# A change to a kernel

A Trainium2 kernel in Tile. Each change is traced through the code before it is run; then its result is given, and at the end why.

## The inputs

From the reference program:

~~~python
kernel_name = 'mk_sandwich_d2_jaxref_r4_773f9b'
~~~

The reference program's inputs, by name, type and shape:

~~~text
L0_attn_hidden_states: float32 [4, 512, 512]
L0_attn_in_proj_w: float32 [1024, 512]
L0_attn_gate_proj_w: float32 [1024, 512]
L0_attn_out_proj_w: float32 [512, 1024]
L0_attn_conv_weight: float32 [1024, 4]
L0_attn_conv_bias: float32 [1024]
L0_attn_dt_w: float32 [16, 64]
L0_attn_dt_b: float32 [16]
L0_attn_A_log: float32 [16, 64]
L0_attn_B: float32 [16, 64]
L0_attn_C: float32 [16, 64]
L0_attn_D: float32 [16, 64]
L0_ffn_gate_weight: float32 [8, 512]
L0_ffn_gate_up_weights: float32 [8, 704, 512]
L0_ffn_down_weights: float32 [8, 512, 352]
L0_ffn_shared_gate_up: float32 [1408, 512]
L0_ffn_shared_down: float32 [512, 704]
L1_attn_Wq: float32 [512, 2048]
L1_attn_Wk: float32 [512, 2048]
L1_attn_Wv: float32 [512, 2048]
L1_attn_Wa: float32 [512, 16]
L1_attn_ba: float32 [16]
L1_attn_Wb: float32 [512, 16]
L1_attn_bb: float32 [16]
L1_attn_Wg: float32 [512, 2048]
L1_attn_Wo: float32 [2048, 512]
L1_attn_qcw: float32 [2048, 4]
L1_attn_qcb: float32 [2048]
L1_attn_kcw: float32 [2048, 4]
L1_attn_kcb: float32 [2048]
L1_attn_vcw: float32 [2048, 4]
L1_attn_vcb: float32 [2048]
L1_attn_ln_w: float32 [128]
L1_attn_ln_b: float32 [128]
L1_ffn_switch_w: float32 [8, 262144]
L1_ffn_switch_b: float32 [8]
L1_ffn_w1: float32 [8, 32, 32]
L1_ffn_b1: float32 [8, 32]
L1_ffn_w2: float32 [8, 32, 32]
L1_ffn_b2: float32 [8, 32]
L1_ffn_w3: float32 [512, 512]
L1_ffn_b3: float32 [512]
~~~

## The kernel

This version passes the check below. Parts that the changes do not touch are left out, as marked.

~~~python
from contextlib import ExitStack
import numpy as np
import concourse.bass as bass
import concourse.tile as tile
from concourse import mybir
from concourse._compat import with_exitstack
F32 = mybir.dt.float32
I32 = mybir.dt.int32
U32 = mybir.dt.uint32
AF = mybir.ActivationFunctionType
ALU = mybir.AluOpType
AX = mybir.AxisListType
ENGINES = [getattr(mybir.EngineType, n) for n in ("PE", "DVE", "Activation", "Pool", "SP")]
P = 128
B, S, D = 4, 512, 512
NT = B * S // P
TPB = S // P
KD = D // P
EPS = 1e-5
CI, H1 = 1024, 16
NCT = CI // P
E, F, NX = 8, 352, 10
FCH = [(0, 128), (128, 128), (256, 96)]
NG = (2 * B * S + E * (P - 1)) // P
H2, CP = 16, P + 1
NPAIR = H2 // 2
BK, NCG = 32, 4
NM = BK // NCG
NB = P // BK
CHUNKS = [(c, j) for c in range(TPB) for j in range(2)]
UNITS = 2 * TPB
E2, HD = 8, 32
def _constants():
    i = np.arange(P)
    eye = np.eye(P)
    parts = {"ident": eye, "center": eye - 1.0 / P}
    row, col = i[:, None], i[None, :]
    parts["unit"] = np.stack(
        [i[:, None] // BK + NCG * np.arange(NM) == n for n in range(BK)], axis=2
    ).reshape(P, -1)
    dpad = np.zeros((P, TPB, CP))
    dpad[i, :, i + 1] = 1.0
    parts["dpad"] = dpad.reshape(P, -1)
    parts["half"] = i[:, None] // HD % 2 == np.arange(2)
    parts["ones"] = np.ones((P, P))
    parts["key"] = np.broadcast_to(E - np.arange(E), (P, E))
    pad1 = np.zeros((P, TPB, CP))
    pad1[:, :, 0] = 1.0
    parts["pad1"] = pad1.reshape(P, -1)
    at, n = {}, 0
# ... lines 51 to 63 stand in the diff
        self.users, self.tile = [], None
    def __call__(self):
        if self.tile is None:
            self.tile = self.make()
        return self.tile
class Op:
    def __init__(self, engine, us, due, trace, after, slots, landing):
        self.engine, self.us, self.due, self.trace = engine, us, due, trace
# ... lines 72 to 78 stand in the diff
    def slot(self, pool, tag, shape, bufs, free=False):
        late = pool is self.late
        def make():
            return (pool[0] if late else pool).tile(list(shape), F32, tag=tag, name=tag, bufs=bufs)
        slot = Slot(make, tag, late)
        queue = self.tags.setdefault(tag, {"bufs": bufs, "order": [], "live": [], "free": free})
        queue["order"].append(slot)
        return slot
    def op(self, engine, us, due, trace, after=(), slots=(), landing=0.0):
        after = [o for o in after if o]
        if any(slot.late for slot in slots):
            after.append(self.opening)
        op = Op(engine, us, due, trace, after, list(slots), landing)
        for slot in op.slots:
            slot.users.append(op)
        self.ops.append(op)
        return op
    def start(self, op, clock):
        at = max(clock, op.ready)
        taken = {}
        for slot in op.slots:
# ... lines 100 to 121 left out
        first = 0
# ... lines 123 to 162 left out
    def trace(self):
        nc, last = self.tc.nc, {}
        for ins in nc.cur_bb.bb.instructions:
            last[ins.engine] = ins.name
        for op in self.sequence():
            known = len(nc.cur_bb.bb.instructions)
            for slot in op.slots:
                slot()
            op.trace()
            for ins in nc.cur_bb.bb.instructions[known:]:
                if ins.engine not in ENGINES:
                    continue
                if ins.engine in last:
                    self.tc.add_manual_dep(
                        ins,
                        last[ins.engine],
                        mybir.DependencyInfo(
                            mybir.DependencyClass.NoSync, mybir.DependencyReason.DATA
                        ),
                        reason="planned order",
                    )
                last[ins.engine] = ins.name
@with_exitstack
def network(ctx: ExitStack, tc: tile.TileContext, a: dict, out: bass.AP):
    nc = tc.nc
    glob = ctx.enter_context(tc.tile_pool(name="glob", bufs=1))
    small = ctx.enter_context(tc.tile_pool(name="small", bufs=4))
    psum = ctx.enter_context(tc.tile_pool(name="psum", bufs=1, space=bass.MemoryType.PSUM))
    dram = ctx.enter_context(tc.tile_pool(name="dram", bufs=2, space=bass.MemoryType.DRAM))
    def ps(tag, shape=(P, 512)):
        return psum.tile(list(shape), F32, tag=tag, name=tag, bufs={"mm": 3, "tr": 3, "sq": 2}[tag])
    x_in = a["x"].rearrange("(i p) d -> i p d", p=P)
    early = ctx.enter_context(ExitStack())
    xp = early.enter_context(tc.tile_pool(name="xp", bufs=1))
    x = [xp.tile([P, D], F32, tag=f"x{i}", name=f"x{i}") for i in range(NT)]
    for i in range(TPB):
# ... lines 199 to 206 stand in the diff
    ident, ones = c("ident"), c("ones")
    xg = dram.tile([NG * P, D], F32, tag="xg", name="xg", bufs=1)
    yg = dram.tile([NG * P, D], F32, tag="yg", name="yg", bufs=1)
    xs = [dram.tile([P, D], F32, tag=f"xs{i}", name=f"xs{i}", bufs=1) for i in range(NT)]
    ys = [dram.tile([P, D], F32, tag=f"ys{i}", name=f"ys{i}", bufs=1) for i in range(NT)]
    mhalf = glob.tile([P, 1], F32, tag="mhalf", name="mhalf")
# ... lines 213 to 215 left out
        mv = small.tile([P, n, 2], F32, tag=f"mv{tag}", name="mv")
        for j, src in enumerate(srcs):
            st = small.tile([P, 6], F32, tag="st", name="st")
            nc.vector.bn_stats(st, src)
            nc.vector.bn_aggr(mv[:, j, :], st)
        rs = small.tile([P, n], F32, tag=f"rs{tag}", name="rs")
# ... lines 222 to 229 left out
        tp = ps("tr")
# ... lines 231 to 233 left out
    def norm_transposed(pool, dst, b):
        tiles = [x[b * TPB + i] for i in range(TPB)]
        mv, rs = stats(tiles, EPS, "x")
        for i in range(TPB):
            xn = pool.tile([P, D], F32, tag="xn", name="xn", bufs=2)
            normalise(xn, tiles[i], mv, rs, i)
            transposed(dst, xn, i)
        return mv, rs
    def residual(pool, i, y):
        mv, rs = stats([y], EPS, "r")
        yn = pool.tile([P, D], F32, tag="xn", name="yn", bufs=2)
        normalise(yn, y, mv, rs, 0)
        nc.gpsimd.tensor_tensor(x[i], x[i], yn, ALU.add)
    def project(dst, w, xT, n=KD):
        for k in range(n):
            nc.tensor.matmul(dst, lhsT=w(k), rhs=xT[:, k, :], start=k == 0, stop=k == n - 1)
    def conv_silu(pool, dst, p, w, bias):
        cv = pool.tile([P, S], F32, tag="cv", name="cv", bufs=2)
        nc.scalar.activation(cv, p, AF.Identity, bias=bias, scale=w[:, 3:4])
        for j in range(1, 4):
            nc.vector.scalar_tensor_tensor(
                cv[:, j:], p[:, : S - j], w[:, 3 - j : 4 - j], cv[:, j:], ALU.mult, ALU.add
            )
        sg = pool.tile([P, S], F32, tag="sg", name="sg", bufs=2)
        nc.scalar.activation(sg, cv, AF.Sigmoid)
        nc.gpsimd.tensor_tensor(dst, cv, sg, ALU.mult)
    def top2(pool, logits, g):
        def t(tag, shape):
            return pool.tile(shape, F32, tag=tag, name=tag, bufs=1)
# ... lines 263 to 270 left out
        ri = t("t2r", [P, g])
        nc.vector.tensor_reduce(ri, e, AX.X, ALU.add)
        nc.vector.reciprocal(ri, ri)
        hots, cur = [], e
        for k in range(2):
# ... lines 276 to 282 left out
            hot = t(f"t2h{k}", [P, g, E])
            nc.vector.tensor_tensor(hot, kk, bc(km), ALU.is_equal)
            hots.append(hot)
            if k == 0:
                cur = t("t2c", [P, g, E])
# ... lines 288 to 298 stand in the diff
            for w, name in ((w_in, "w_in"), (w_gate, "w_gate")):
                src = a[name].rearrange("(k p) c -> p k c", p=P)
                for k in range(KD):
                    nc.scalar.dma_start(w[:, k, :], src[:, k, :])
            src = a["w_out"].rearrange("(k p) d -> p k d", p=P)
            for k in range(0, NCT, 2):
# ... lines 305 to 393 stand in the diff
        with (
            tc.tile_pool(name="w2", bufs=2) as wp,
            tc.tile_pool(name="s2", bufs=1) as sp,
            tc.tile_pool(name="e2", bufs=2) as ep,
# ... lines 398 to 425 left out
                        pg, pu = ps("mm"), ps("mm")
# ... lines 427 to 433 left out
                    pd = ps("tr")
# ... lines 435 to 449 left out
                xT = home.tile([P, KD, S], F32, tag="xT", name="xT")
                norms.append(norm_transposed(sp, xT, b))
                lg = ps("sq")[:, : TPB * E]
# ... lines 453 to 474 left out
            def t(tag, shape, dtype=F32):
                return sp.tile(shape, dtype, tag=tag, name=tag)
# ... lines 477 to 481 left out
            inside = ps("sq")[:, : NT * E]
            nc.tensor.matmul(inside, lhsT=before, rhs=flat, start=True, stop=True)
            totals = ps("sq")[:, : NT * E]
# ... lines 485 to 503 left out
            tiles = t("tiles", [P, E])
# ... lines 505 to 533 left out
                gate = glob.tile([P, NT], F32, tag=f"gate{k}", name="gate")
# ... lines 535 to 550 left out
                xn = sp.tile([P, D], F32, tag="xn", name="row", bufs=2)
# ... lines 552 to 571 left out
                p = ps("tr")
# ... lines 573 to 576 left out
                pg, pu = ps("mm")[:, :F], ps("mm")[:, :F]
# ... lines 578 to 588 left out
                p = ps("tr")
# ... lines 590 to 597 left out
                pd = ps("sq")
# ... lines 599 to 614 left out
    def upper_layer(first):
        with (
            tc.tile_pool(name="b3", bufs=1, reuse_waits="tile") as bp,
            tc.tile_pool(name="p3", bufs=1, reuse_waits="tile") as pl,
        ):
# ... lines 620 to 650 left out
            def slot(tag, shape, bufs):
                return plan.slot(pl, tag, shape, bufs)
# ... lines 653 to 658 left out
            def bank(tag):
                return plan.slot(psum, tag, (P, 512), {"mm": 3, "tr": 3, "sq": 2}[tag], free=True)
# ... lines 661 to 664 left out
            def mm(dst, lhsT, rhs, start=True, stop=True):
                nc.tensor.matmul(dst, lhsT=lhsT, rhs=rhs, start=start, stop=stop)
            def rstd(rs, v, eps):
                nc.gpsimd.tensor_scalar(rs, v, eps, None, ALU.add)
                nc.gpsimd.tensor_tensor(rs, rs, mhalf.to_broadcast(list(rs.shape)), ALU.pow)
            def row_stats(src, where, due, after, us=0.7):
                mv, rs = (plan.slot(pl, n, [P, w], 6, free=True) for n, w in (("mv", 2), ("rs", 1)))
                def aggregate():
                    st = small.tile([P, 6], F32, tag="st", name="st")
# ... lines 674 to 680 stand in the diff
                return op(
                    "DVE",
                    us,
                    due,
                    lambda: nc.vector.tensor_scalar(
                        dst(), src(), mv()[:, 0:1], rs(), ALU.subtract, ALU.mult
                    ),
                    [r, *after],
                    [mv, rs, *where],
                )
            def columns(dst, src, i, due, after):
                tp = bank("tr")
                def turn():
                    for k in range(KD):
                        nc.tensor.transpose(one(tp(), k), one(src(), k), ident)
# ... lines 696 to 707 left out
            def shared_last(due):
# ... lines 709 to 712 left out
                def product(p, w, k, rhs, due, after, slots, stop):
                    return op("PE", 0.88, due, lambda: mm(p(), w(), rhs(), k == 0, stop), after, slots)
# ... lines 715 to 777 left out
                def renew():
                    first["close"]()
                    plan.late.append(
                        ctx.enter_context(
                            tc.tile_pool(name="l3", bufs=1, side="right", reuse_waits="tile")
# ... lines 783 to 785 left out
            def begin(b, due):
                xT = plan.slot(pl, "xT3", [P, KD, S], 3, free=True)
                turned, stored[b] = [], []
                for i in range(TPB):
# ... lines 790 to 820 left out
                    ad = op(
# ... lines 822 to 824 left out
                        lambda xr=xr, yr=yr: nc.gpsimd.tensor_tensor(xr(), xr(), yr(), ALU.add),
# ... lines 826 to 904 left out
                def keep():
                    nc.sync.dma_start(dd()[0], al().rearrange("h c t -> h (c t)"))
                    nc.sync.dma_start(dd()[1], ga())
                kept = op("SP", 0.2, due, keep, [sc], [al, ga, dd], landing=3.0)
                return {"xT": xT, "turned": turned, "dd": dd, "kept": kept, "nb": nb, "scaled": scaled}
# ... lines 910 to 916 stand in the diff
                for k in range(KD):
                    ops.append(
                        op(
                            "PE",
# ... lines 921 to 930 left out
            def prepare(seq, h, blocks, due):
# ... lines 932 to 954 left out
                    [m, seq["nb"]],
                )
# ... lines 957 to 963 stand in the diff
                        (1, qk, lambda: qk()[:, 0, :]),
                        (0, qk, lambda: qk()[:, 1, :]),
                        (2, vT, lambda: vT()),
                    )
                ):
                    d = due + 0.1 * n
                    w, cv, sg = slot("wh", [P, KD * P], 5), slot("cv", [P, S], 2), slot("sg", [P, S], 2)
# ... lines 971 to 974 left out
                    last = op(
# ... lines 976 to 982 left out
                        [p, cv],
                    )
# ... lines 985 to 991 stand in the diff
                                p()[:, : S - t],
                                cw[:, j, h, 3 - t : 4 - t],
                                cv()[:, t:],
# ... lines 995 to 1020 left out
                for half in range(2):
# ... lines 1022 to 1052 left out
                    masked.append(op("DVE", 0.7, due + 0.2, mask, [*pe, sc], [p, lp, m]))
                def give():
                    for n in range(NB):
                        at = q[n]
# ... lines 1057 to 1063 stand in the diff
                hd["kq"] = []
                for j in range(2):
                    hd["kq"].append(
# ... lines 1067 to 1089 left out
                def turn():
                    for cc in range(TPB - 1):
                        nc.tensor.transpose(one(tp(), cc), one(qk()[:, 0, :], cc), ident)
# ... lines 1093 to 1108 left out
            def solve(pair, heads, blocks, yi, free, due):
                lb, xb = slot("lb", [P, BK, BK], 1), slot("xb", [P, NM, BK], 1)
                def take():
                    flat = blocks().rearrange("j c n i t -> (j c n) (i t)")
                    for g in range(NCG):
                        nc.sync.dma_start(
# ... lines 1115 to 1121 stand in the diff
                    0.45,
                    due,
                    lambda: nc.gpsimd.tensor_copy(
                        xb(), c("unit").rearrange("p (m t) -> p m t", m=NM)
# ... lines 1126 to 1129 left out
                for i in range(BK - 1):
# ... lines 1131 to 1145 left out
                    d = due + 0.4 * i / BK
                    last = op("DVE", us, d, multiply, [last, ld], [lb, xb, term])
                    last = op("DVE", us, d, add, [last], [xb, term])
                solved = kept_slot("solved", [BK, NM, NCG, BK])
# ... lines 1150 to 1161 stand in the diff
                    return lps[u // TPB]()[at, u % TPB, 0, cols]
                def view(p, w):
                    return p()[:, : UNITS * w].rearrange("p (u c) -> p u c", c=w)
                turned = []
# ... lines 1166 to 1179 left out
                copies = {0: ("DVE", nc.vector.tensor_copy), 2: ("ACT", nc.scalar.copy)}
# ... lines 1181 to 1200 left out
                ps = {0: bank("tr"), 2: bank("tr")}
                def other(ps=ps):
                    for u in range(UNITS):
                        for n, p in ps.items():
# ... lines 1205 to 1211 stand in the diff
                        due + 0.05,
                        lambda n=n: yi[q[n], :, q[n + 1]],
                        lambda n=n, p=p: view(p, BK)[q[n]],
# ... lines 1215 to 1246 left out
            def recur(heads, yi, inverse, due):
# ... lines 1248 to 1250 left out
                for cc in range(TPB):
# ... lines 1252 to 1258 left out
                    for j, hd in enumerate(heads):
                        vT, lp, kq, gc, kt = hd["tiles"]
                        def error(j=j, p=p, vT=vT, kq=kq, st=st, cc=cc):
                            mm(half(p, j), one(vT(), cc), c("center"), True, not st)
                            if st:
                                mm(half(p, j), kq()[:, 0, cc - 1, :], st()[:, j, :], False, True)
# ... lines 1265 to 1271 stand in the diff
                                [p, r, vT, kq, *([st] if st else [])],
                            )
                        )
# ... lines 1275 to 1301 left out
                                mm(half(p, j), hd["tiles"][4]()[:, cc, :], u()[:, j, :])
# ... lines 1303 to 1308 left out
                            [p, u, st, *(hd["tiles"][4] for hd in heads)],
# ... lines 1310 to 1318 left out
                                        hd["tiles"][3]()[:, cc : cc + 1],
# ... lines 1320 to 1329 left out
                            [p, st, *([old] if old else []), *(hd["tiles"][3] for hd in heads)],
# ... lines 1331 to 1334 left out
                        vT, lp, kq, gc, kt = hd["tiles"]
# ... lines 1336 to 1357 left out
                    for j in range(2):
                        squares = lateslot("squares", [P, P], 1)
                        at = 2 * cc + j
# ... lines 1361 to 1367 stand in the diff
                                    o[cc]()[:, j, :],
                                    AF.Square,
                                    accum_out=ss()[:, at : at + 1],
# ... lines 1371 to 1375 left out
                return o, ss, outs, used
            def finish(seq, pair, o, ss, outs, y, due):
                rs = lateslot("rso", [P, UNITS], 2)
# ... lines 1379 to 1385 stand in the diff
                    h = 2 * pair + j
                    wg, wo = lateslot("wg", [P, KD * P], 2), lateslot("wo", [P, D], 2)
# ... lines 1388 to 1407 left out
                for j in range(2):
# ... lines 1409 to 1426 left out
                    def turn(p=p, j=j):
                        for cc in range(TPB):
                            nc.tensor.transpose(one(p(), cc), o[cc]()[:, j, :], ident)
# ... lines 1430 to 1441 left out
                    gated.append(
                        (
                            oT,
                            op(
# ... lines 1446 to 1448 left out
                                lambda oT=oT, gt=gt: nc.gpsimd.tensor_tensor(
# ... lines 1450 to 1496 left out
            def route(b, y, sums, due):
# ... lines 1498 to 1562 left out
                def t(tag, shape):
                    return lateslot(tag, shape, 1)
# ... lines 1565 to 1579 left out
                def choose():
# ... lines 1581 to 1584 left out
                    for k in range(2):
# ... lines 1586 to 1590 left out
                        if k == 0:
# ... lines 1592 to 1594 left out
                            now = cur()
                    nc.vector.tensor_tensor(
                        tmp(), hot(), ex().unsqueeze(1).to_broadcast([P, 2, E2]), ALU.mult
# ... lines 1598 to 1604 stand in the diff
                        pick(),
                        w12[:, 0].unsqueeze(1).to_broadcast([P, 2, HD, E2]),
                        hot().unsqueeze(2).to_broadcast([P, 2, HD, E2]),
# ... lines 1608 to 1660 left out
            def experts_of(b, r, due):
# ... lines 1662 to 1722 left out
                for i in range(TPB):
# ... lines 1724 to 1748 left out
                    ad = op(
# ... lines 1750 to 1752 left out
                        lambda xf=xf, yn=yn: nc.gpsimd.tensor_tensor(xf(), xf(), yn(), ALU.add),
# ... lines 1754 to 1790 left out
            plan.trace()
    state_space()
    upper_layer(experts())
def _by_channel(v, n):
# ... lines 1795 to 1801 stand in the diff
    dtw = t["L0_attn_dt_w"].reshape(CI)
# ... lines 1803 to 1810 stand in the diff
    for j in range(2):
        gu[j, :, :F] = shared[:, j * F : (j + 1) * F]
# ... lines 1813 to 1830 left out
    k2[:, P + E * NT : P + E * NT + NT] = np.arange(NT) * P
    k2[:, P + E * NT + NT :] = np.arange(NG)
    w12 = np.stack([t["L1_ffn_w1"].transpose(2, 1, 0), t["L1_ffn_w2"].transpose(2, 1, 0)], axis=1)
    b12 = np.stack([t["L1_ffn_b1"].T, t["L1_ffn_b2"].T], axis=1)
# ... lines 1835 to 1841 stand in the diff
        "w_out": t["L0_attn_out_proj_w"].T,
        "wr": _by_channel(t["L0_ffn_gate_weight"].T, KD),
# ... lines 1844 to 1872 left out
~~~

## The check

Each version is built for the chip and then run in the instruction-level simulator with its race detector on. The run must end, and the outputs must be finite and agree with the reference within bounds. A version can fail by a data race, a semaphore race, a deadlock, NaN or inf, wrong values, a read of memory that it has not written, or a refusal by the build. The simulator fills memory that was never written with NaN and refuses most reads of bytes that still belong to an earlier tile. Tile gives a tile its slot at its first write; tiles of one tag take their slots in the order in which the code first writes them, while other ready work may be reordered; a deadlock over slots is found when the kernel is built.

## Change 1, to the kernel above

~~~diff
--- before.py
+++ after.py
@@ -51,13 +51,9 @@
     for name, a in parts.items():
         at[name] = (n, n + a.shape[1])
         n += a.shape[1]
-    sel = np.zeros((H1, NCT, P))
-    for ct in range(NCT):
-        for half in range(2):
-            sel[2 * ct + half, ct, half * 64 : (half + 1) * 64] = 1.0
     packed = np.concatenate([np.asarray(a, np.float32) for a in parts.values()], axis=1)
-    return packed, at, sel.reshape(H1, -1).astype(np.float32)
-CONST, AT, SEL = _constants()
+    return packed, at
+CONST, AT = _constants()
 class Slot:
     def __init__(self, make, tag, late):
         self.make, self.tag, self.late = make, tag, late
@@ -72,7 +68,7 @@
         self.after, self.slots, self.landing = after, slots, landing
         self.then, self.missing, self.ready = [], 0, 0.0
 class Plan:
-    CROSS, DRAIN, AHEAD = 0.2, 0.2, 2.5
+    CROSS, DRAIN, AHEAD = 0.1, 0.2, 2.5
     def __init__(self, tc):
         self.tc, self.ops, self.tags = tc, [], {}
         self.late, self.opening = [], None
@@ -199,8 +195,6 @@
         nc.sync.dma_start(x[i], x_in[i])
     const = glob.tile([P, CONST.shape[1]], F32, tag="const", name="const")
     nc.scalar.dma_start(const, a["const"])
-    for i in range(TPB, NT):
-        nc.sync.dma_start(x[i], x_in[i])
     def c(name):
         lo, hi = AT[name]
         return const[:, lo:hi]
@@ -288,11 +282,9 @@
                 nc.vector.scalar_tensor_tensor(cur, hot, -2.0, e, ALU.mult, ALU.add)
         return e, ri, hots
     def state_space():
-        with tc.tile_pool(name="w1", bufs=1) as wp, tc.tile_pool(name="s1", bufs=2) as sp:
+        with tc.tile_pool(name="w1", bufs=1) as wp, tc.tile_pool(name="s1", bufs=1) as sp:
             prm = wp.tile([P, a["p1"].shape[1]], F32, tag="prm", name="prm")
             nc.scalar.dma_start(prm, a["p1"])
-            sel = wp.tile([H1, NCT * P], F32, tag="sel", name="sel")
-            nc.scalar.dma_start(sel, a["sel"])
             w_in = wp.tile([P, KD, CI], F32, tag="w_in", name="w_in")
             w_gate = wp.tile([P, KD, CI], F32, tag="w_gate", name="w_gate")
             w_out = wp.tile([P, NCT, D], F32, tag="w_out", name="w_out")
@@ -305,89 +297,343 @@
                 nc.scalar.dma_start(w_out[:, k : k + 2, :], src[:, k : k + 2, :])
             cw = prm[:, 0:32].rearrange("p (c k) -> p c k", k=4)
             cb, al, Bc, Cc, Dc = (prm[:, 32 + 8 * j : 40 + 8 * j] for j in range(5))
-            dtw = prm[:, 72:200].rearrange("p (c h) -> p c h", h=H1)
-            dtb = prm[:H1, 200:201]
+            dtw = prm[:, 72 : 72 + NCT * BK].rearrange("p (c h) -> p c h", h=BK)
+            dtb = prm[:, 72 + NCT * BK : 74 + NCT * BK]
             A = wp.tile([P, NCT], F32, tag="A", name="A")
             nc.scalar.activation(A, al, AF.Exp)
             nc.vector.tensor_scalar(A, A, -1.0, None, ALU.mult)
+            BC = wp.tile([P, NCT], F32, tag="BC", name="BC")
+            nc.vector.tensor_tensor(BC, Bc, Cc, ALU.mult)
             zero = wp.tile([P, D], F32, tag="zero", name="zero")
             nc.gpsimd.memset(zero, 0.0)
-            tiles = xg.rearrange("(j p) d -> p j d", p=P)
-            for j in range(0, NG, 13):
-                nc.sync.dma_start(
-                    tiles[:, j : j + 13, :], zero.unsqueeze(1).to_broadcast([P, 13, D])
-                )
+            plan = Plan(tc)
+            op = plan.op
+            HALF, LAST, OUT = 0.4, 0.2, 1.0
+            def slot(tag, shape, bufs):
+                return plan.slot(sp, tag, shape, bufs)
+            def bank(tag):
+                return plan.slot(psum, tag, (P, 512), {"mm": 3, "tr": 3, "sq": 2}[tag], free=True)
+            there = op("LD", 6.0, -9.0, lambda: None)
+            in_there = op("LD", 9.0, -9.0, lambda: None, [there])
+            gate_there = op("LD", 9.0, -9.0, lambda: None, [in_there])
+            out_there = op("LD", 9.0, -9.0, lambda: None, [gate_there])
+            def row_stats(src, where, due, after):
+                mv, rs = (plan.slot(sp, n, [P, w], 6, free=True) for n, w in (("mv", 2), ("rs", 1)))
+                def aggregate():
+                    st = small.tile([P, 6], F32, tag="st", name="st")
+                    nc.vector.bn_stats(st, src())
+                    nc.vector.bn_aggr(mv(), st)
+                def rstd():
+                    nc.gpsimd.tensor_scalar(rs(), mv()[:, 1:2], EPS, None, ALU.add)
+                    nc.gpsimd.tensor_tensor(rs(), rs(), mhalf, ALU.pow)
+                v = op("DVE", 0.9, due, aggregate, after, [mv, *where])
+                return mv, rs, op("POOL", 0.95, due, rstd, [v], [mv, rs])
+            def normalised(dst, src, st, where, due, us):
+                mv, rs, ready = st
+                return op(
+                    "DVE",
+                    us,
+                    due,
+                    lambda: nc.vector.tensor_scalar(
+                        dst(), src(), mv()[:, 0:1], rs(), ALU.subtract, ALU.mult
+                    ),
+                    [ready],
+                    [mv, rs, *where],
+                )
+            def product(p, lhsT, rhs, first, last, due, after, slots, us=0.88):
+                return op(
+                    "PE",
+                    us,
+                    due,
+                    lambda: nc.tensor.matmul(p(), lhsT=lhsT(), rhs=rhs(), start=first, stop=last),
+                    after,
+                    slots,
+                )
+            def clear(j, due):
+                tiles = xg.rearrange("(j p) d -> p j d", p=P)
+                op(
+                    "SP",
+                    0.42,
+                    due,
+                    lambda: nc.sync.dma_start(
+                        tiles[:, j : j + 3, :], zero.unsqueeze(1).to_broadcast([P, 3, D])
+                    ),
+                )
+            def decay_steps(half, X, made, d):
+                cts = sorted(X)
+                zp, zs = bank("sq"), slot("zs", [P, S], 1)
+                def steps():
+                    for j, ct in enumerate(cts):
+                        nc.tensor.matmul(
+                            zp()[j * BK : (j + 1) * BK, :],
+                            lhsT=dtw[:, ct, :],
+                            rhs=X[ct](),
+                            start=True,
+                            stop=True,
+                        )
+                last = op("PE", 2.3, d, steps, list(made.values()), [zp, zs, *X.values()])
+                last = op("ACT", 0.6, d, lambda: nc.scalar.copy(zs(), zp()), [last], [zp, zs])
+                zd, dd = (plan.slot(dram, n, [2 * NB, S], 2) for n in ("zd", "dtd"))
+                def store():
+                    for j in range(NB):
+                        nc.sync.dma_start(zd()[j * 2 : j * 2 + 2, :], zs()[j * BK : j * BK + 2, :])
+                last = op("SP", 1.7, d, store, [last], [zs, zd], landing=1.5)
+                z, w, s, q, r = (slot(n, [P, BK], 1) for n in ("sz", "sw", "sa", "sb", "sc"))
+                last = op(
+                    "SP",
+                    0.42,
+                    d,
+                    lambda: nc.sync.dma_start(z(), zd().rearrange("h (c t) -> (h c) t", t=BK)),
+                    [last],
+                    [zd, z],
+                    landing=2.5,
+                )
+                def before():
+                    nc.vector.tensor_scalar(z(), z(), dtb[:, half : half + 1], None, ALU.add)
+                    nc.vector.tensor_scalar(w(), z(), -1.0, None, ALU.mult)
+                    nc.vector.tensor_tensor(w(), w(), z(), ALU.min)
+                last = op("DVE", 0.4, d, before, [last], [z, w])
+                last = op(
+                    "ACT", 2.8, d, lambda: nc.scalar.activation(w(), w(), AF.Exp), [last], [w]
+                )
+                def softplus():
+                    nc.vector.tensor_scalar(s(), w(), 2.0, None, ALU.add)
+                    nc.vector.reciprocal(s(), s())
+                    nc.vector.tensor_tensor(s(), s(), w(), ALU.mult)
+                    nc.vector.tensor_tensor(q(), s(), s(), ALU.mult)
+                    nc.vector.tensor_scalar(r(), q(), 1.0 / 17.0, None, ALU.mult)
+                    for n in (15, 13, 11, 9, 7, 5, 3):
+                        nc.vector.scalar_tensor_tensor(r(), r(), 1.0 / n, q(), ALU.add, ALU.mult)
+                    nc.vector.scalar_tensor_tensor(r(), r(), 1.0, s(), ALU.add, ALU.mult)
+                    nc.vector.tensor_scalar(z(), z(), 0.0, 0.5, ALU.max, ALU.mult)
+                    nc.vector.tensor_tensor(r(), r(), z(), ALU.add)
+                    nc.vector.tensor_scalar(r(), r(), 2.0, None, ALU.mult)
+                last = op("DVE", 2.5, d, softplus, [last], [z, w, s, q, r])
+                kept = op(
+                    "SP",
+                    0.42,
+                    d,
+                    lambda: nc.sync.dma_start(dd().rearrange("h (c t) -> (h c) t", t=BK), r()),
+                    [last],
+                    [r, dd],
+                    landing=1.5,
+                )
+                return kept, dd
+            def sequence(b, due):
+                xT = slot("xT", [P, KD, S], 2)
+                turned = []
+                for i in range(TPB):
+                    xi = x[b * TPB + i]
+                    ld = there
+                    if b:
+                        ld = op(
+                            "SP",
+                            0.42,
+                            due - 0.8,
+                            lambda xi=xi, i=i: nc.sync.dma_start(xi, x_in[b * TPB + i]),
+                            landing=3.5,
+                        )
+                    d = due - 0.3 + 0.02 * i
+                    xn = slot("xn", [P, D], 2)
+                    st = row_stats(lambda xi=xi: xi, [xn], d, [ld])
+                    no = normalised(xn, lambda xi=xi: xi, st, [xn], d, 0.55)
+                    tp = bank("tr")
+                    def turn(tp=tp, xn=xn):
+                        for k in range(KD):
+                            nc.tensor.transpose(
+                                tp()[:, k * P : (k + 1) * P], xn()[:, k * P : (k + 1) * P], ident
+                            )
+                    t = op("PE", 0.6, d, turn, [no], [tp, xn, xT])
+                    turned.append(
+                        op(
+                            "ACT",
+                            0.6,
+                            d,
+                            lambda tp=tp, i=i: nc.scalar.copy(
+                                xT()[:, :, i * P : (i + 1) * P],
+                                tp().rearrange("p (k t) -> p k t", k=KD),
+                            ),
+                            [t],
+                            [tp, xT],
+                        )
+                    )
+                def projection(w, ready, ct, d, into):
+                    p, last = bank("mm"), None
+                    for k in range(KD):
+                        last = product(
+                            p,
+                            lambda k=k: w[:, k, ct * P : (ct + 1) * P],
+                            lambda k=k: xT()[:, k, :],
+                            k == 0,
+                            k == KD - 1,
+                            d,
+                            [*turned, ready, last],
+                            [p, xT, *into],
+                        )
+                    return p, last
+                G, gated, after = [], [], []
+                for half in range(2):
+                    cts = range(half * NB, half * NB + NB)
+                    at = due + (LAST if b == B - 1 else HALF) * half
+                    X, made = {}, {}
+                    for ct in cts:
+                        d = at + 0.03 * (ct % NB)
+                        cv, sg = slot("cv", [P, S], 2), slot("sg", [P, S], 2)
+                        xc = slot("X", [P, S], 9)
+                        p, last = projection(w_in, in_there, ct, d, [cv, sg, xc])
+                        last = op(
+                            "ACT",
+                            0.78,
+                            d,
+                            lambda p=p, cv=cv, ct=ct: nc.scalar.activation(
+                                cv(), p(), AF.Identity, bias=cb[:, ct : ct + 1], scale=cw[:, ct, 3:4]
+                            ),
+                            [last],
+                            [p, cv],
+                        )
+                        for t in range(1, 4):
+                            last = op(
+                                "DVE",
+                                0.75,
+                                d,
+                                lambda p=p, cv=cv, ct=ct, t=t: nc.vector.scalar_tensor_tensor(
+                                    cv()[:, t:],
+                                    p()[:, : S - t],
+                                    cw[:, ct, 3 - t : 4 - t],
+                                    cv()[:, t:],
+                                    ALU.mult,
+                                    ALU.add,
+                                ),
+                                [last],
+                                [p, cv],
+                            )
+                        last = op(
+                            "ACT",
+                            0.63,
+                            d,
+                            lambda cv=cv, sg=sg: nc.scalar.activation(sg(), cv(), AF.Sigmoid),
+                            [last],
+                            [cv, sg],
+                        )
+                        X[ct] = xc
+                        made[ct] = op(
+                            "POOL",
+                            1.3,
+                            d,
+                            lambda cv=cv, sg=sg, xc=xc: nc.gpsimd.tensor_tensor(
+                                xc(), cv(), sg(), ALU.mult
+                            ),
+                            [last],
+                            [cv, sg, xc],
+                        )
+                    kept, dd = decay_steps(half, X, made, at + 0.15)
+                    after.append(kept)
+                    gates = {}
+                    for ct in cts:
+                        d = at + 0.15 + 0.03 * (ct % NB)
+                        g = slot("G", [P, S], 16)
+                        p, last = projection(w_gate, gate_there, ct, d, [g])
+                        G.append(g)
+                        gates[ct] = op(
+                            "ACT",
+                            0.6,
+                            d,
+                            lambda p=p, g=g: nc.scalar.activation(g(), p(), AF.Sigmoid),
+                            [last],
+                            [p, g],
+                        )
+                    dps, das = ([slot(n, [P, S], m) for _ in cts] for n, m in (("dp", 5), ("da", 6)))
+                    d = at + 0.3
+                    loads = []
+                    for ct, dp in zip(cts, dps):
+                        def spread(ct=ct, dp=dp):
+                            h = 2 * (ct % NB)
+                            nc.sync.dma_start(
+                                dp(), dd()[h : h + 2].unsqueeze(1).to_broadcast([2, P // 2, S])
+                            )
+                        loads.append(op("SP", 0.42, d, spread, [kept], [dd, dp], landing=3.0))
+                    def decays(cts=cts, dps=dps, das=das):
+                        for ct, dp, da in zip(cts, dps, das):
+                            nc.scalar.activation(da(), dp(), AF.Exp, scale=A[:, ct : ct + 1])
+                    ready = op("ACT", 5.1, d, decays, loads, [*dps, *das])
+                    for n, ct in enumerate(cts):
+                        xc, g, dp, da = X[ct], G[ct], dps[n], das[n]
+                        d = at + 0.3 + 0.05 * n
+                        st = slot("state", [P, S], 2)
+                        last = op(
+                            "DVE",
+                            0.7,
+                            d,
+                            lambda dp=dp, xc=xc, ct=ct: nc.vector.scalar_tensor_tensor(
+                                dp(), dp(), BC[:, ct : ct + 1], xc(), ALU.mult, ALU.mult
+                            ),
+                            [ready, made[ct]],
+                            [dp, xc],
+                        )
+                        last = op(
+                            "DVE",
+                            1.3,
+                            d,
+                            lambda dp=dp, da=da, st=st: nc.vector.tensor_tensor_scan(
+                                st(), da(), dp(), 0.0, ALU.mult, ALU.add
+                            ),
+                            [last],
+                            [dp, da, st],
+                        )
+                        last = op(
+                            "DVE",
+                            0.7,
+                            d,
+                            lambda st=st, xc=xc, ct=ct: nc.vector.scalar_tensor_tensor(
+                                st(), xc(), Dc[:, ct : ct + 1], st(), ALU.mult, ALU.add
+                            ),
+                            [last],
+                            [st, xc],
+                        )
+                        gated.append(
+                            op(
+                                "POOL",
+                                1.3,
+                                d,
+                                lambda g=g, st=st: nc.gpsimd.tensor_tensor(
+                                    g(), st(), g(), ALU.mult
+                                ),
+                                [last, gates[ct]],
+                                [g, st],
+                            )
+                        )
+                for i in range(TPB):
+                    n, d = b * TPB + i, due + OUT + 0.08 * i + (0.3 if b == B - 2 else 0.0)
+                    ends = b == B - 1
+                    po = bank("tr" if ends and i >= 2 else "sq")
+                    last, yn = None, slot("yn", [P, D], 2)
+                    for ct in range(NCT):
+                        last = product(
+                            po,
+                            lambda ct=ct, i=i: G[ct]()[:, i * P : (i + 1) * P],
+                            lambda ct=ct: w_out[:, ct, :],
+                            ct == 0,
+                            ct == NCT - 1,
+                            d - 0.4 if ends and ct < NB else d,
+                            [*(gated[:NB] + after if ends and ct < NB else gated), out_there, last],
+                            [po, G[ct]],
+                        )
+                    st = row_stats(po, [po, yn], d, [last])
+                    no = normalised(yn, po, st, [po, yn], d, 0.82)
+                    ad = op(
+                        "POOL",
+                        1.3,
+                        d,
+                        lambda n=n, yn=yn: nc.gpsimd.tensor_tensor(x[n], x[n], yn(), ALU.add),
+                        [no],
+                        [yn],
+                    )
+                    op("SP", 0.42, d, lambda n=n: nc.sync.dma_start(xs[n], x[n]), [ad], landing=3.0)
             for b in range(B):
-                xT = sp.tile([P, KD, S], F32, tag="xT", name="xT")
-                norm_transposed(sp, xT, b)
-                X = []
-                for ct in range(NCT):
-                    p = ps("mm")
-                    project(p, lambda k: w_in[:, k, ct * P : (ct + 1) * P], xT)
-                    xc = sp.tile([P, S], F32, tag="X", name="X", bufs=12)
-                    conv_silu(sp, xc, p, cw[:, ct, :], cb[:, ct : ct + 1])
-                    X.append(xc)
-                zp = ps("sq")[:H1, :]
-                for ct in range(NCT):
-                    nc.tensor.matmul(
-                        zp, lhsT=dtw[:, ct, :], rhs=X[ct], start=ct == 0, stop=ct == NCT - 1
-                    )
-                dt = softplus(sp, zp, dtb)
-                G = []
-                for ct in range(NCT):
-                    p = ps("mm")
-                    project(p, lambda k: w_gate[:, k, ct * P : (ct + 1) * P], xT)
-                    g = sp.tile([P, S], F32, tag="G", name="G", bufs=10)
-                    nc.scalar.activation(g, p, AF.Sigmoid)
-                    G.append(g)
-                for ct in range(NCT):
-                    one = slice(ct, ct + 1)
-                    dp = ps("tr")
-                    nc.tensor.matmul(
-                        dp, lhsT=sel[:, ct * P : (ct + 1) * P], rhs=dt, start=True, stop=True
-                    )
-                    da = sp.tile([P, S], F32, tag="da", name="da")
-                    nc.scalar.activation(da, dp, AF.Exp, scale=A[:, one])
-                    u = sp.tile([P, S], F32, tag="u", name="u")
-                    nc.vector.scalar_tensor_tensor(u, dp, Bc[:, one], X[ct], ALU.mult, ALU.mult)
-                    st = sp.tile([P, S], F32, tag="state", name="state")
-                    nc.vector.tensor_tensor_scan(st, da, u, 0.0, ALU.mult, ALU.add)
-                    dx = sp.tile([P, S], F32, tag="dx", name="dx")
-                    nc.scalar.activation(dx, X[ct], AF.Identity, scale=Dc[:, one])
-                    nc.vector.scalar_tensor_tensor(dx, st, Cc[:, one], dx, ALU.mult, ALU.add)
-                    nc.gpsimd.tensor_tensor(G[ct], dx, G[ct], ALU.mult)
-                for i in range(TPB):
-                    po = ps("sq")
-                    for ct in range(NCT):
-                        nc.tensor.matmul(
-                            po,
-                            lhsT=G[ct][:, i * P : (i + 1) * P],
-                            rhs=w_out[:, ct, :],
-                            start=ct == 0,
-                            stop=ct == NCT - 1,
-                        )
-                    residual(sp, b * TPB + i, po)
-                    nc.sync.dma_start(xs[b * TPB + i], x[b * TPB + i])
-    def softplus(pool, zp, bias):
-        def t(tag):
-            return pool.tile([H1, S], F32, tag=tag, name=tag, bufs=1)
-        z, w, s, q, r = t("sz"), t("sw"), t("ss"), t("sq_"), t("sr")
-        nc.vector.tensor_scalar(z, zp, bias, None, ALU.add)
-        nc.scalar.activation(w, zp, AF.Abs, bias=bias)
-        nc.scalar.activation(w, w, AF.Exp, scale=-1.0)
-        nc.vector.tensor_scalar(s, w, 2.0, None, ALU.add)
-        nc.vector.reciprocal(s, s)
-        nc.vector.tensor_tensor(s, s, w, ALU.mult)
-        nc.vector.tensor_tensor(q, s, s, ALU.mult)
-        nc.vector.tensor_scalar(r, q, 1.0 / 17.0, None, ALU.mult)
-        for n in (15, 13, 11, 9, 7, 5, 3):
-            nc.vector.scalar_tensor_tensor(r, r, 1.0 / n, q, ALU.add, ALU.mult)
-        nc.vector.scalar_tensor_tensor(r, r, 1.0, s, ALU.add, ALU.mult)
-        nc.vector.tensor_scalar(z, z, 0.0, 0.5, ALU.max, ALU.mult)
-        nc.vector.tensor_tensor(r, r, z, ALU.add)
-        dt = pool.tile([H1, S], F32, tag="dt", name="dt", bufs=2)
-        nc.vector.tensor_scalar(dt, r, 2.0, None, ALU.mult)
-        return dt
+                sequence(b, float(b))
+            for j in range(NG // 3):
+                clear(3 * j, 0.8 + 0.2 * j)
+            plan.trace()
     def experts():
         later = ctx.enter_context(ExitStack())
         lp = later.enter_context(tc.tile_pool(name="t2", bufs=1, side="right"))
@@ -674,7 +920,7 @@
                     nc.vector.bn_stats(st, src())
                     nc.vector.bn_aggr(mv(), st)
                 s = op("DVE", us + 0.2, due, aggregate, after, [mv, *where])
-                r = op("POOL", 0.85, due, lambda: rstd(rs(), mv()[:, 1:2], EPS), [s], [mv, rs])
+                r = op("POOL", 0.95, due, lambda: rstd(rs(), mv()[:, 1:2], EPS), [s], [mv, rs])
                 return mv, rs, r
             def normalised(dst, src, st, where, due, us=0.66, after=()):
                 mv, rs, r = st
@@ -910,7 +1156,7 @@
             def load(dst, src, due, after=(), landing=3.5, view=lambda v: v, slots=()):
                 def fetch():
                     nc.sync.dma_start(view(dst()), src() if callable(src) else src)
-                return op("SP", 0.1, due, fetch, after, [dst, *slots], landing=landing)
+                return op("SP", 0.42, due, fetch, after, [dst, *slots], landing=landing)
             def projected(w, weight, seq, due, after, into):
                 p = bank("mm")
                 ops = []
@@ -957,7 +1203,7 @@
                 def scan():
                     flat = m().rearrange("p c t -> p (c t)")
                     nc.vector.tensor_tensor_scan(flat, ag()[:, 0, :], flat, 0.0, ALU.mult, ALU.add)
-                sc = op("DVE", 1.35, due, scan, [d1, ld], [m, ag])
+                sc = op("DVE", 1.25, due, scan, [d1, ld], [m, ag])
                 done = {}
                 for n, (j, dst, view) in enumerate(
                     (
@@ -985,7 +1231,7 @@
                     for t in range(1, 4):
                         last = op(
                             "DVE",
-                            0.68,
+                            0.75,
                             d,
                             lambda p=p, cv=cv, j=j, t=t: nc.vector.scalar_tensor_tensor(
                                 cv()[:, t:],
@@ -1057,7 +1303,7 @@
                         nc.sync.dma_start(
                             blocks()[h % 2, :, n].rearrange("c i t -> i c t"), lp()[at, :, 0, at]
                         )
-                hd["given"] = op("SP", 0.3, due + 0.2, give, masked, [lp, blocks], landing=2.5)
+                hd["given"] = op("SP", 1.8, due + 0.2, give, masked, [lp, blocks], landing=1.4)
                 kq, gc = slot("kq", [P, 2, TPB - 1, P], 4), slot("gc", [P, TPB], 4)
                 def g():
                     return ag()[:, 1, :].rearrange("p (c t) -> p c t", c=TPB)
@@ -1115,7 +1361,7 @@
                             lb()[g * BK : (g + 1) * BK].rearrange("p i t -> p (i t)"), flat
                         )
                 ld = op(
-                    "SP", 0.3, due, take, [hd["given"] for hd in heads], [lb, blocks], landing=3.0
+                    "SP", 1.75, due, take, [hd["given"] for hd in heads], [lb, blocks], landing=3.4
                 )
                 last = op(
                     "POOL",
@@ -1150,12 +1396,12 @@
                 def give():
                     for g in range(NCG):
                         nc.sync.dma_start(solved()[:, :, g, :], xb()[g * BK : (g + 1) * BK])
-                gv = op("SP", 0.3, due + 0.4, give, [last], [xb, solved], landing=2.5)
+                gv = op("SP", 2.5, due + 0.4, give, [last], [xb, solved], landing=1.4)
                 def back():
                     view = solved().rearrange("(u n) m g t -> n (m g) u t", n=NB)
                     for n in range(NB):
                         nc.sync.dma_start(yi[q[n], :, q[n]], view[n])
-                return op("SP", 0.3, due + 0.4, back, [gv, *free], [solved], landing=3.0)
+                return op("SP", 1.85, due + 0.4, back, [gv, *free], [solved], landing=0.5)
             def merge(heads, yi, solved, free, due):
                 lps = [hd["lp"] for hd in heads]
                 def lower(u, at, cols):
@@ -1205,7 +1451,7 @@
                             m = n + 1
                             mm(view(p, BK)[q[n], u, :], wt()[q[m], u, :], yi[q[m], u, q[m]])
                         mm(view(ps[0], BK)[q[1], u, :], yi[q[1], u, q[1]], wt()[q[1], u, :])
-                pe = op("PE", 1.4, due + 0.05, other, one_side, [*ps.values(), wt])
+                pe = op("PE", 1.55, due + 0.05, other, one_side, [*ps.values(), wt])
                 level = [
                     moved(
                         n,
@@ -1265,7 +1511,7 @@
                         pe.append(
                             op(
                                 "PE",
-                                0.42 if st else 0.16,
+                                0.53 if st else 0.27,
                                 d,
                                 error,
                                 [state, hd["v"], hd["kq"][0] if st else None],
@@ -1361,7 +1607,7 @@
                         outs.append(
                             op(
                                 "ACT",
-                                0.5,
+                                0.35,
                                 d + 0.15,
                                 lambda cc=cc, j=j, at=at, squares=squares: nc.scalar.activation(
                                     squares(),
@@ -1379,7 +1625,7 @@
                 def scale():
                     rstd(rs(), ss(), EPS)
                     nc.gpsimd.tensor_scalar(rs(), rs(), -(float(P) ** 0.5), None, ALU.mult)
-                sc = op("POOL", 2.2, due, scale, outs, [ss, rs])
+                sc = op("POOL", 2.4, due, scale, outs, [ss, rs])
                 gates, gated = [], []
                 ws, wos = [], []
                 for j in range(2):
@@ -1598,7 +1844,7 @@
                     )
                     nc.vector.tensor_reduce(gate(), tmp(), AX.X, ALU.add)
                     nc.vector.tensor_scalar(gate(), gate(), ri(), None, ALU.mult)
-                v = op("DVE", 2.8, d, choose, [v], [ri, ex, mk, kk, cur, hot, tmp, gate])
+                v = op("DVE", 3.4, d, choose, [v], [ri, ex, mk, kk, cur, hot, tmp, gate])
                 mask = c("half")
                 def inner():
                     nc.vector.tensor_tensor(
@@ -1795,7 +2041,7 @@
     return v.reshape(n, P, -1).transpose(1, 0, 2).reshape(P, -1)
 def _arrays(t):
     f = np.float32
-    p1 = np.zeros((P, 201), f)
+    p1 = np.zeros((P, 74 + NCT * BK), f)
     p1[:, 0:32] = _by_channel(t["L0_attn_conv_weight"], NCT)
     for j, name in enumerate(("conv_bias", "A_log", "B", "C", "D")):
         p1[:, 32 + 8 * j : 40 + 8 * j] = _by_channel(t[f"L0_attn_{name}"].reshape(CI), NCT)
@@ -1803,8 +2049,9 @@
     for ct in range(NCT):
         for half in range(2):
             r = slice(half * 64, half * 64 + 64)
-            p1[r, 72 + ct * H1 + 2 * ct + half] = dtw[ct * P + half * 64 :][:64]
-    p1[:H1, 200] = t["L0_attn_dt_b"]
+            p1[r, 72 + ct * BK + half] = dtw[ct * P + half * 64 :][:64]
+    for half in range(2):
+        p1[:, 72 + NCT * BK + half] = t["L0_attn_dt_b"][half * 8 + np.arange(P) // 16]
     shared = t["L0_ffn_shared_gate_up"].T
     gu = np.empty((NX, D, 2 * F), f)
     dn = np.empty((NX, F, D), f)
@@ -1835,7 +2082,6 @@
     arrays = {
         "x": t["L0_attn_hidden_states"].reshape(B * S, D),
         "const": CONST,
-        "sel": SEL,
         "p1": p1,
         "w_in": t["L0_attn_in_proj_w"].T,
         "w_gate": t["L0_attn_gate_proj_w"].T,
~~~

### Trace

1. Hunks in order.
- `_constants`: `sel`/`SEL` removed.
- `Plan.CROSS` 0.2 to 0.1.
- Loads of `x[4..15]` removed from the prologue.
- `state_space` head: pool `s1` bufs 1; `sel` tile removed.
- `state_space` body: `dtw` is [P, 8, 32], `dtb` [P, 2], new `BC`; the layer is rebuilt as planned ops. Tags xT(2), xn(2), cv(2), sg(2), X(9), G(16), dp(5), da(6), state(2), yn(2), zs(1), five [P, 32] tags, mv/rs; DRAM tags zd, dtd(2); PSUM mm/tr/sq; `xg` cleared in groups of 3.
- Twelve hunks in `upper_layer`: cost and landing numbers only.
- `_arrays`: `p1` widened to 74+256 = 330 columns, new `dtw`/`dtb` packing; `"sel"` dropped.

2. Clearing `xg`. NG = (4096 + 8·127)//128 = 5112//128 = 39; the old step 13 gives 3 groups, the new NG//3 = 13 groups of 3 cover tiles 0..38. `zero` is memset before any planned op. Full cover.

3. Loads of `x`. `sequence` loads `x[b*TPB+i]` for b = 1..3 under `if b`; b = 0 keeps the prologue loop. `row_stats` has `[ld]` in `after`, so the DMA is traced before `bn_stats`. In `lambda xi=xi, i=i`, `b` is the function argument. All 16 tiles have a writer before a reader.

4. SBUF, per partition, 2 KiB per [P, 512] tile. s1: xT 16, xn 4, cv 4, sg 4, X 18, G 32, dp 10, da 12, state 4, yn 4, zs 2 = 110 KiB, plus under 1.5 KiB of small tags. Old s1: xT 16, xn 4, cv 4, sg 4, X 24, G 20, da/u/state/dx 16, softplus 10, dt 4 = 102 KiB, plus `sel` 4 KiB in w1: 106. w1: weights 48, zero 2, prm 1.3. xp 32. `const`: 128+128+256+516+2+128+8+516 = 1682 floats, 6.6 KiB. Sum about 202 KiB, with `small` about 1 KiB more. In bytes: 112640 + 640 (five [P,32]) + 384 (mv, rs at 32 B × 12) + 51200 + 1344 + 64 + 32768 + 6752 + about 1000 = about 206,800, against about 208 KiB = 212,992 usable, the figure in the Trainium skill, "SBUF — State Buffer". About 6 KB remain; other `glob` tags lie in lines left out. It fits on the printed lines.

5. `steps`. Four matmuls write `zp()[j*32:(j+1)*32, :]`, K = 128, M = 32, N = 512, partitions 0, 32, 64, 96. Does `start=True` at j = 1 clear j = 0? The Trainium skill, "PSUM — Partial Sum Buffer", gives the zero region as bank × written quadrants, clears bits and not data, and lets different column tiles share a bank. Each j has its own quadrant and none accumulates. All 128 partitions are written, so `copy(zs(), zp())` reads no unwritten PSUM; columns 2..31 of `dtw` are zero, giving finite zeros. Start 96 is among the legal tile positions.

6. Layouts. Head 2ct+half uses channels of tile ct only, so one matmul per ct suffices. `store`: zd rows 2j, 2j+1 from `zs` partitions 32j, 32j+1: row h = local head. `"h (c t) -> (h c) t", t=32`: c = 16, partition = 16h + c, 8·16 = 128. `dtb` column `half` holds `dt_b[half*8 + p//16]`, matching for p = 0 (head 8·half) and p = 127 (head 8·half+7). Columns 328 and 329 lie within 330. min(−z, z) = −|z| gives exp(−|z|), as before. `BC` folds C into a scan started at 0.0, linear, so C·state is unchanged; then X·D + state. The arithmetic agrees.

7. `spread`. It reads `dd()[h:h+2]` broadcast to [2, 64, 512] into `dp` [128, 512]: partitions 0..63 head h, 64..127 head h+1, same element count, repeated source permitted. Which `dd`? The signature is `def spread(ct=ct, dp=dp)`; `dd` is not bound. It is a local of `sequence`, rebound by `kept, dd = decay_steps(...)` on each trip of `for half in range(2)`. Trace functions run only in `plan.trace()`, after all four `sequence` calls have returned. At that time `dd` is the half-1 slot for both halves. The op's `slots=[dd, dp]` and `after=[kept]` were evaluated at definition and name the half-0 slot.

8. Following it, b = 0. Half 0, ct = 0: the op waits on the half-0 `kept` (due 0.15) and is due 0.3. Its trace calls `dd()`, which runs `make()` for the half-1 slot and reads rows 0..1 of that tile. The only writer of that tile is the half-1 `kept` (due 0.55), at the end of four projections, convolutions, `steps`, two DRAM hops and softplus that start at due 0.4. Could the plan place it first? Half-0 loads are ready as soon as the half-0 `kept` lands, and tags zs, sz..sc with one buffer put the half-1 chain behind the half-0 chain by at least store, reload, Exp and softplus. Five `dp` slots are free. So the spread is traced before any write of that tile. ct = 1..3 read rows 2..7 likewise. Half 1 (ct = 4..7) reads its own slot correctly. For b = 3, LAST = 0.2 narrows the gap; even if the write came first, half 0 would receive heads 8..15, wrong values. `Plan.sequence` is left out. No order makes this correct.

9. Form of the failure. A read is traced on a DRAM tile with no prior write. Either the builder objects, or the run reads unwritten bytes at b = 0. The Trainium skill does not say how the builder treats a read before the first write. If the read were let through, the bytes would be NaN.

10. Other closures. `turn` binds tp, xn; `decays` binds cts, dps, das; `decay_steps` and `projection` are fresh scopes per call, and `X` there is an argument; `G[ct]`, `xT`, `w` are stable; output lambdas bind ct, i, n, yn; `po` is passed as an argument. Only `dd` is late-bound.

11. Engines and slots. GpSimd touches mv, rs, mhalf, zero, cv, sg, xc, g, st, x, yn, all SBUF. DVE reads one PSUM tensor per instruction (`p()` or `po`). `decays` needs 4 dp of 5 and 4 da of 6 at once; G needs 8 of 16; X 8 of 9; the last sequence holds 2 sq and 2 tr banks, with `after` putting both `zp` uses first. `trace` chains new instructions to the last per engine. The removed block held no explicit waits. The `upper_layer` hunks alter only ordering estimates; the slot logic is left out.

12. Weighing. The late-bound `dd` is a fault on every schedule and is met at the first half-0 `spread` of b = 0, before any value reaches an output. Build-time refusal by space or by the broadcast DMA is possible but not shown. The forecast is a read of the half-1 `dtd` tile before it is written; refusal at build, NaN, or wrong values are the lesser alternatives.

Verdict before the run: it reads memory that it has not written, or goes out of bounds (chance of passing: 2 in 100).

### Result

The version produced NaN or inf.

~~~text
NonfiniteError: dtd_495 has 65536 nan elements, 100%
~~~

## Trying a fix

Steps 7 and 8 found this fault. The message's tag `dtd` is the DRAM tile behind `dd`, and 65536 elements is 128 partitions × 512, the whole of one `dp` tile as `spread` delivers it, so all of the read was unwritten. The repair must bind `dd` when `spread` is defined.

~~~diff
--- before.py
+++ after.py
@@ -547,5 +547,5 @@
                     loads = []
                     for ct, dp in zip(cts, dps):
-                        def spread(ct=ct, dp=dp):
+                        def spread(ct=ct, dp=dp, dd=dd):
                             h = 2 * (ct % NB)
                             nc.sync.dma_start(
~~~

With `dd=dd`, each half's `spread` reads the slot that its own `kept` wrote, and the op already lists that slot and waits on `kept`. No tile, count or space total changes. The remaining risk is a second fault that NaN hid: the unprinted planner's slot handling, wrong values from the new packing, or the cleared `xg` order. The trace found the layouts and other closures sound, so a pass is likely. Chance of passing: 85 in 100.

The patched version passed the check.

The run confirms that binding `dd` when `spread` is defined removes the non-finite read, and that the outputs then agree with the reference; the patched version was not run on a chip. The patch cures the fault: each half reads the tile its own `kept` wrote. It adds no wait and gives up no part of the change. The printed closures show no other place to mend.

## Why change 1 failed

The rule comes from Python and the code: a closure looks up a free name when it runs, while the lists given to `op` are evaluated when the op is defined. Before the change the matmul that read `dt` was issued in straight-line code in the same pass of the loop, so no later rebinding could reach it.

A chip would be harmed too (not run). By the code, ct = 0..3 would take either stale bytes or the steps of heads 8..15 in place of heads 0..7.

The trace in hindsight. Steps 7 and 8 decided it. The reported form was ranked too low: step 12 put NaN among "the lesser alternatives", yet the unwritten read was reported as non-finite.

The result settles step 9's doubt: the build accepted this read traced before the tile's first write. The pass of the patched version settles that the tiles fit and that the broadcast DMA is accepted, for the build and simulator only. Steps 4, 8 and 11 rested partly on left-out lines (`glob` tags, `Plan.sequence`, slot logic).

To carry over. When a change turns straight-line code into closures that are traced later, check every free name in each closure for a rebinding between the closure's definition and its call, by a later pass of an enclosing loop or by a later assignment in the same function. Compare the tile that the body reads at trace time with the slot and producer given in the op's `slots` and `after` lists.
